# Transformer forward pass with linear attention, routed experts and quaternion mixing

A Trainium2 kernel in raw Bass, and a series of changes to it. Each change is traced through the code, then its result is given.

The kernel keeps the 4096 tokens on chip and runs a first layer stack, a routing stage and a second layer stack, each as separate programs for the engines, ordered by semaphores. In each stack, steps are given a place on a common time line, and `pipeline.run` emits them for the first layer, for a `Fori` loop over the middle layers and for the last layer (in the first stack each such layer is one batch). Within a step, `before(name)` is the number of steps of that name that stand earlier, and most waits compare a semaphore with such a count. In the second layer tiles of 512 tokens stand 8 places apart, and the routed blocks of 256 rows stand 64/12 places apart. `LNB` serves the normalisations, `banks[4]` the block transposes and down products, and `banks[6]` and `banks[7]` the projections guarded by `banks_free`.

## The inputs

The reference program's inputs, by name, type and shape:

~~~text
L0_attn_x: float32 [4, 1024, 128]
L0_attn_Wqkv: float32 [128, 384]
L0_attn_bqkv: float32 [384]
L0_attn_Wg: float32 [128, 341]
L0_attn_bg: float32 [341]
L0_attn_Wu: float32 [128, 341]
L0_attn_bu: float32 [341]
L0_attn_Wd: float32 [341, 128]
L0_attn_bd: float32 [128]
L0_attn_g1: float32 [128]
L0_attn_b1: float32 [128]
L0_attn_g2: float32 [128]
L0_attn_b2: float32 [128]
L0_ffn_Wg: float32 [8, 128, 512]
L0_ffn_Wu: float32 [8, 128, 512]
L0_ffn_Wd: float32 [8, 512, 128]
L1_attn_ln1_w: float32 [4, 128]
L1_attn_ln1_b: float32 [4, 128]
L1_attn_attn_w: float32 [4, 128, 384]
L1_attn_attn_b: float32 [4, 384]
L1_attn_aproj_w: float32 [4, 128, 128]
L1_attn_aproj_b: float32 [4, 128]
L1_attn_ln2_w: float32 [4, 128]
L1_attn_ln2_b: float32 [4, 128]
L1_attn_fc_w: float32 [4, 128, 512]
L1_attn_fc_b: float32 [4, 512]
L1_attn_mproj_w: float32 [4, 512, 128]
L1_attn_mproj_b: float32 [4, 128]
L1_ffn_conf_w: float32 [8, 128]
L1_ffn_conf_b: float32 [8]
L1_ffn_gate_w: float32 [8, 512, 128]
L1_ffn_up_w: float32 [8, 512, 128]
L1_ffn_down_w: float32 [8, 128, 512]
L1_ffn_wealth: float32 [8]
~~~

## The kernel

This version passes the check below. Parts that the changes do not touch are left out, as marked.

~~~python
from contextlib import ExitStack
import numpy as np
import concourse.bass as bass
from concourse import mybir
F32 = mybir.dt.float32
F32R = mybir.dt.float32r
ALU = mybir.AluOpType
ACT = mybir.ActivationFunctionType
AX = mybir.AxisListType
P = 128
TOK = 4096
TILE = 512
GROUPS = TILE // P
SEQ = 1024
BATCHES = TOK // SEQ
HALVES = SEQ // TILE
TILES = TOK // TILE
EXPERTS = 8
FF = 512
CHUNKS = FF // P
H0 = 341
H0_ROWS = [min(P, H0 - P * c) for c in range(3)]
LAYERS = 4
BLOCK = 256
BLOCKS = 2 * TOK // BLOCK + EXPERTS - 1
NG = TOK // P
EPS = 1e-5
ATTN_EPS = 1e-6
ROUND = 12582912.0
TURN = 6.283185
def kernel_program(nc, A):
    with ExitStack() as whole:
        def sem_of(ctx):
            return lambda name: ctx.enter_context(nc.semaphore(name))
        def sb_of(ctx):
            return lambda name, shape, dt=F32: ctx.enter_context(nc.sbuf_tensor(name, shape, dt))
        sb = sb_of(whole)
        X = sb("X", [P, TOK])
# ... lines 39 to 47 left out
        banks = [whole.enter_context(nc.psum_tensor(f"bank{i}", [P, TILE], F32)) for i in range(8)]
        XC = sb("XC", [P, TILE])
        SQ = sb("SQ", [P, TILE])
        XS = sb("XS", [P, TILE])
        HI = sb("HI", [P, TILE], F32R)
        LO = sb("LO", [P, TILE], F32R)
        VAR = sb("VAR", [P, GROUPS])
        RSTD = sb("RSTD", [P, GROUPS])
        RHL = sb("RHL", [P, 2 * GROUPS])
        RT = sb("RT", [2 * GROUPS, P], F32R)
        SH = sb("SH", [P, 4, TILE])
        LNB = banks[5]
        x_first_loaded = sem_of(whole)("x_first_loaded")
        Z = sb("Z", [P, TOK])
        LG = sb("LG", [P, TOK // P, EXPERTS])
        later_loaded = sem_of(whole)("later_loaded")
        LATER = 5
        rows = sb("rows", [P, 3, EXPERTS])
        LC = sb("LC", [P, LAYERS, 16])
        hartley = sb("hartley", [P, P])
        filled = sem_of(whole)("filled")
        xg, yg = (nc.dram_tensor(n, (BLOCKS * BLOCK, P), F32, kind="Internal").ap() for n in ("xg", "yg"))
        def split3(pe, out, w_hi, w_lo, x_hi, x_lo):
            pe.matmul(out, w_hi, x_hi, start=True, stop=False)
            pe.matmul(out, w_lo, x_hi, start=False, stop=False)
            return pe.matmul(out, w_hi, x_lo, start=False, stop=True)
# ... lines 74 to 87 left out
            def at(self, it, n, each=1):
                return it * (self.per * each) + n * each
        def pe_sums(pe, ps, it, n, lhs, col):
            pe.wait_ge(ps.copied, ps.at(it, n + 1))
            for g in range(GROUPS):
                mm = pe.matmul(LNB[:, g:g + 1], lhs[:, g * P:(g + 1) * P], col, start=True, stop=True)
            mm.then_inc(ps.sums_done, 1)
        def act_var(act, ps, it, n, eps_col):
            act.wait_ge(ps.sums_done, ps.at(it, n + 1))
            act.wait_ge(ps.power_step, ps.at(it, n, 3))
            act.activation(VAR[:], LNB[:, 0:GROUPS], ACT.Identity, bias=eps_col).then_inc(ps.var_copied, 1)
        def pool_power(pool, ps, it, n, power):
            pool.wait_ge(ps.var_copied, ps.at(it, n + 1))
            pool.wait_ge(ps.turned, ps.at(it, n))
            pool.wait_ge(ps.power_step, ps.at(it, n, 3))
            pool.tensor_tensor(RSTD[:], VAR[:], power[:], ALU.pow).then_inc(ps.power_step, 1)
            pool.wait_ge(ps.power_step, ps.at(it, n, 3) + 1)
            pool.tensor_tensor(RHL[:, 0:GROUPS].bitcast(F32R), RSTD[:], ones[:], ALU.mult).then_inc(ps.power_step, 1)
            pool.wait_ge(ps.power_step, ps.at(it, n, 3) + 2)
            pool.tensor_tensor(RHL[:, GROUPS:].bitcast(F32R), RSTD[:], RHL[:, 0:GROUPS],
                               ALU.subtract).then_inc(ps.power_step, 1)
        def pe_turn(pe, ps, it, n):
            pe.wait_ge(ps.power_step, ps.at(it, n + 1, 3))
            pe.transpose(LNB[0:2 * GROUPS, P:2 * P], RHL[:], ident[:]).then_inc(ps.turned, 1)
        def act_rows(act, ps, it, n):
            act.wait_ge(ps.turned, ps.at(it, n + 1))
            act.wait_ge(ps.spread, ps.at(it, n))
            act.activation(RT[:], LNB[0:2 * GROUPS, P:2 * P], ACT.Copy).then_inc(ps.rows_copied, 1)
        def pe_spread(pe, ps, it, n):
            pe.wait_ge(ps.rows_copied, ps.at(it, n + 1))
            for g in range(GROUPS):
                mm = pe.matmul(LNB[:, g * P:(g + 1) * P], pick[:, g, :], RT[:], start=True, stop=True)
            mm.then_inc(ps.spread, 1)
        def act_centred(act, ps, it, n):
            act.wait_ge(ps.source_done, ps.at(it, n + 1))
            act.wait_ge(ps.scaled, ps.at(it, n))
            act.activation(XC[:], LNB[:], ACT.Copy)
            act.wait_ge(ps.sums_done, ps.at(it, n))
            act.activation(SQ[:], LNB[:], ACT.Square).then_inc(ps.copied, 1)
# ... lines 127 to 129 left out
            def _(sp):
                for dst, src in ((ident, A["c_ident"]), (centre, A["c_centre"]), (pick_raw, A["c_pick"])):
                    sp.dma_start(dst[:], src).then_inc(loaded, 16)
                sp.dma_start(X[:, 0:SEQ], A["xT"][:, 0:SEQ]).then_inc(x_first_loaded, 16)
                sp.wait_ge(loaded, 48)
            @block.vector
            def _(dve):
                dve.memset(mean_col[:], 1.0 / P)
                dve.memset(ones[:], 1.0)
                dve.memset(eps_col[:], EPS)
                dve.memset(attn_eps_col[:], ATTN_EPS)
                dve.memset(power_half[:], -0.5)
                dve.memset(power_one[:], -1.0).then_inc(made, 1)
                dve.wait_ge(loaded, 48)
                dve.tensor_copy(pick[:], pick_raw[:]).then_inc(made, 1)
                dve.wait_ge(made, 2)
# ... lines 146 to 151 left out
        TOKROWS = sb("TOKROWS", [P, NG, P])
        PLACE = sb("PLACE", [P, 2, NG], mybir.dt.uint32)
        WEIGHT = sb("WEIGHT", [P, 2, NG])
        OWNER = sb("OWNER", [1, BLOCKS + 1], mybir.dt.int32)
# ... lines 156 to 176 left out
    def steps(self, w, layer):
        for name, off, k, seen in self.windows[w]:
            def before(other, seen=seen):
                return seen[other] if isinstance(layer, int) else (layer - w) * self.per_layer[other] + seen[other]
            yield name, layer + off, k, before
    def run(self, engine, body):
        body(0, 0)
        with engine.Fori(1, self.layers - 1) as l:
            body(1, l)
        body(self.layers - 1, self.layers - 1)
def less(n, by):
    return max(n - by, 0) if isinstance(n, int) else n - by
def first_layer_steps():
    span, out = HALVES * EXPERTS * CHUNKS, []
    for b in range(BATCHES):
        def put(place, name, k=0):
            out.append((b * span + place, name, b, k))
        for s in range(span):
            put(s, "expert", s)
        if b == 0:
            put(-0.5, "split_attn")
            for e in range(EXPERTS):
                put(max(4 * e - 6, e - 12), "split", e)
        def scaling(place, kind, h):
            for gap, name in ((0, "centre"), (1.1, "sums"), (2.7, "turn"), (3.7, "spread")):
                put(place + gap, name, (h, kind))
            put(place + 4.3, "end_" + kind, h)
# ... lines 204 to 222 left out
def first_layer(nc, A, sem, sb, ctx, g):
# ... lines 224 to 230 left out
    GUH = sb("GUH", [P, EXPERTS, 2 * FF], F32R)
    GUL = sb("GUL", [P, EXPERTS, 2 * FF], F32R)
    WDH = sb("WDH", [P, EXPERTS, CHUNKS * P], F32R)
    WDL = sb("WDL", [P, EXPERTS, CHUNKS * P], F32R)
    raw = sb("raw0", [P, 2, 3 * FF])
    AW = 3 * P + 2 * H0
    attn_raw = sb("attn_raw", [P, AW])
    AH = sb("AH", [P, AW], F32R)
    AL = sb("AL", [P, AW], F32R)
    WDA = sb("WDA", [P, 3, P])
# ... lines 241 to 244 left out
    NH = sb("NH", [P, HALVES, TILE], F32R)
    NL = sb("NL", [P, HALVES, TILE], F32R)
    KV = sb("KV", [P, HALVES * GROUPS, 2 * P + 2])
    KVS = sb("KVS", [P, P + 2])
    QP = sb("QP", [P, TILE])
    QE = sb("QE", [P, TILE])
    KE = QE[:].rearrange("p (g d) -> p g d", g=GROUPS)
    YA = attn_raw[:, 0:TILE]
    YF = attn_raw[:, TILE:2 * TILE]
# ... lines 254 to 256 left out
    GX = rest[:, 4 * TILE:6 * TILE].rearrange("p (h n) -> p h n", h=HALVES)
    HH = sb("HH", [P, 2, TILE], F32R)
    HL = sb("HL", [P, 2, TILE], F32R)
    STEPS = HALVES * EXPERTS * CHUNKS
    HALF = EXPERTS * CHUNKS
    SMALL = 6
# ... lines 263 to 279 left out
    def x_tile(ap, b, h):
        return ap[:, bass.ds(b * SEQ + h * TILE, TILE)]
    def attn_cols(part, lo):
        w = AL if lo else AH
        return w[:, part * P:(part + 1) * P]
    def ffn2_cols(up, c, lo):
        w = AL if lo else AH
        a = 3 * P + up * H0 + c * P
        return w[:, a:a + H0_ROWS[c]]
# ... lines 289 to 292 left out
        def expert(e):
            if e >= 2:
                sp.wait_ge(lo_split, e - 1)
            sp.dma_start(raw[:, e % 2, :], A["w0_gud"][e]).then_inc(raw_loaded[e % 2], 16)
# ... lines 297 to 316 left out
    def _(act):
        def product_hi(n, k):
            act.wait_ge(h_ready, n + 1)
            act.wait_ge(down_done, less(n, 1))
            act.activation(HH[:, k % 2, :], SH[:, k % 4, :], ACT.Copy).then_inc(hh_done, 1)
        def body(w, layer):
            for name, b, k, before in pipeline.steps(w, layer):
# ... lines 324 to 360 left out
                elif name == "keys":
                    act.wait_ge(kv_biased, 2 * n + 2)
                    act.wait_ge(k_ready, n)
                    act.wait_ge(q_ready, before("query"))
                    act.activation(KE, KV[:, k * GROUPS:(k + 1) * GROUPS, 0:P], ACT.Relu, scale=-1.0).then_inc(k_min, 1)
                    act.wait_ge(k_min, n + 1)
                    act.activation(KE, KE, ACT.Exp, scale=-1.0).then_inc(k_exp, 1)
                elif name == "kv_sum":
                    act.wait_ge(kvs_done, n + 1)
                    act.wait_ge(ps.sums_done, before("sums"))
                    act.activation(KVS[:], banks[6][:, 0:P + 2], ACT.Copy).then_inc(kvs_copied, 1)
                elif name == "query":
# ... lines 373 to 377 left out
                    act.wait_ge(q_copied, n + 1)
                    act.activation(QE[:], QP[:], ACT.Relu, scale=-1.0).then_inc(q_min, 1)
                    act.wait_ge(q_min, n + 1)
                    act.activation(QE[:], QE[:], ACT.Exp, scale=-1.0).then_inc(q_exp, 1)
                elif name == "end_norm1":
                    act.wait_ge(ps.scaled, before("spread"))
                    act.wait_ge(yf_ready, n)
                    act.wait_ge(lo_split, EXPERTS)
                    act.activation(X1, XS[:], ACT.Identity, bias=cols[:, B1:B1 + 1],
                                   scale=cols[:, G1:G1 + 1]).then_inc(x1_ready, 1)
                    act.wait_ge(x1_ready, n + 1)
                    act.wait_ge(gu2_done, 3 * n)
# ... lines 390 to 425 left out
    def _(dve):
        def product_lo(n, k):
            dve.wait_ge(hh_done, n + 1)
            dve.wait_ge(down_done, less(n, 1))
            dve.tensor_tensor(HL[:, k % 2, :], SH[:, k % 4, :], HH[:, k % 2, :].bitcast(F32),
                              ALU.subtract).then_inc(hl_done, 1)
        def add_experts(n, b, h):
            dve.wait_ge(down_done, (n + 1) * HALF)
            dve.scalar_tensor_tensor(x_tile(X, b, h), banks[4][:], cols[:, B2:B2 + 1], x_tile(X, b, h),
                                     ALU.add, ALU.add).then_inc(o_added, 1)
        def body(w, layer):
            for name, b, k, before in pipeline.steps(w, layer):
# ... lines 438 to 446 left out
                elif name == "expert":
# ... lines 448 to 451 left out
                    dve.tensor_tensor(SH[:, k % 4, :], SH[:, k % 4, :], banks[2 + k % 2][:],
                                      ALU.mult).then_inc(h_ready, 1)
                    if w == BATCHES - 1 and k == STEPS - 1:
                        product_lo(n, k)
# ... lines 456 to 466 left out
                elif name == "spread":
# ... lines 468 to 473 left out
                    dve.wait_ge(logits_done, before("logits"))
                    dve.tensor_tensor(XS[:], XC[:], LNB[:], ALU.mult).then_inc(ps.scaled, 1)
                elif name == "keys":
                    for half in range(2):
# ... lines 478 to 485 left out
                    kk = KV[:, k * GROUPS:(k + 1) * GROUPS, 0:P]
                    dve.scalar_tensor_tensor(kk, kk, 0.0, KE, ALU.max, ALU.add).then_inc(k_ready, 1)
                elif name == "query":
                    dve.wait_ge(q_exp, n + 1)
                    dve.scalar_tensor_tensor(QP[:], QP[:], 0.0, QE[:], ALU.max, ALU.add).then_inc(q_ready, 1)
                elif name == "end_attn":
                    dve.wait_ge(attn_lo, 1)
                    dve.wait_ge(ps.scaled, before("spread"))
                    dve.wait_ge(ps.source_done, before("centre"))
                    dve.wait_ge(nl_done, before("end_norm0"))
                    dve.tensor_tensor(YA, NH[:, k, :].bitcast(F32), NL[:, k, :].bitcast(F32), ALU.add).then_inc(ya_step, 1)
                    dve.wait_ge(ya_step, n + 1)
                    dve.tensor_tensor(YA, YA, XS[:], ALU.add).then_inc(ya_ready, 1)
                elif name == "ffn2":
# ... lines 500 to 502 left out
                    dve.scalar_tensor_tensor(H2[0:m, c, :], banks[7][0:m, :], cols[0:m, BU + c:BU + c + 1],
                                             H2[0:m, c, :], ALU.add, ALU.mult).then_inc(h2_ready, 1)
                elif name == "ffn2_add":
                    dve.wait_ge(down2_done, n + 1)
                    dve.wait_ge(ps.source_done, before("centre"))
                    dve.scalar_tensor_tensor(YF, banks[6][:], cols[:, BD:BD + 1], X1,
                                             ALU.add, ALU.add).then_inc(yf_ready, 1)
                elif name == "end_norm2":
                    dve.wait_ge(ps.scaled, before("spread"))
                    dve.wait_ge(x_ready, before("finish"))
                    dve.wait_ge(lo_split, EXPERTS)
                    dve.tensor_scalar(GX[:, k, :], XS[:], cols[:, G2:G2 + 1], None, ALU.mult).then_inc(gx_ready, 1)
        pipeline.run(dve, body)
    @block.tensor
    def _(pe):
        pe.wait_ge(ones_set, 1)
        def down(n, b, k):
            if k < 0:
                b, k = b - 1, k + STEPS
            e, c = k // CHUNKS % EXPERTS, k % CHUNKS
            first, last = k % HALF == 0, k % HALF == HALF - 1
            pe.wait_ge(hl_done, n + 1)
            if first:
                pe.wait_ge(o_added, b * HALVES + k // HALF)
            w_hi, w_lo = (w[:, e, c * P:(c + 1) * P] for w in (WDH, WDL))
            pe.matmul(banks[4][:], w_hi, HH[:, k % 2, :], start=first, stop=False)
            pe.matmul(banks[4][:], w_lo, HH[:, k % 2, :], start=False, stop=False)
            pe.matmul(banks[4][:], w_hi, HL[:, k % 2, :], start=False, stop=last).then_inc(down_done, 1)
        def banks_free(before):
            pe.wait_ge(kv_biased, 2 * before("keys"))
            pe.wait_ge(kvs_copied, before("kv_sum"))
            pe.wait_ge(q_copied, before("query"))
            pe.wait_ge(h2_ready, before("ffn2"))
            pe.wait_ge(yf_ready, before("ffn2_add"))
            pe.wait_ge(logits_copied, before("logits"))
        def body(w, layer):
            for name, b, k, before in pipeline.steps(w, layer):
# ... lines 540 to 559 left out
                elif name == "centre":
# ... lines 561 to 567 left out
                    elif kind in ("norm0", "norm3"):
# ... lines 569 to 572 left out
                        else:
                            pe.wait_ge(g["x_first_loaded"], 16)
                        pe.matmul(LNB[:], centre[:], x_tile(X, b, h), start=True, stop=True).then_inc(ps.source_done, 1)
                    else:
                        pe.wait_ge(ya_ready if kind == "norm1" else yf_ready, tiles)
# ... lines 578 to 632 left out
def routing(nc, A, sem, sb, ctx, g):
    Z, LG, TOKROWS, PLACE, WEIGHT, OWNER, ident, ones, banks, rows = (
        g[k] for k in ("Z", "LG", "TOKROWS", "PLACE", "WEIGHT", "OWNER", "ident", "ones", "banks", "rows"))
    WIDE = [P, NG, EXPERTS]
    TH = sb("TH", WIDE)
    BID = sb("BID", WIDE)
    LEFT = sb("LEFT", WIDE)
    EQ = sb("EQ", WIDE)
    ONE = sb("ONE", [P, 2, NG, EXPERTS])
    ONE1, ONE2 = ONE[:, 0], ONE[:, 1]
    CHOSEN = sb("CHOSEN", [P, EXPERTS, NG])
# ... lines 644 to 647 left out
    CNT = sb("CNT", [P, 2])
    FILL = sb("FILL", [P, EXPERTS])
    END = [sb(f"END{i}", [P, 2 * EXPERTS]) for i in range(2)]
    SLOT = sb("SLOT", [P, EXPERTS, NG])
    PICKED = sb("PICKED", [P, 2, NG, EXPERTS])
    PLACEF = sb("PLACEF", [P, 2, NG])
    PAST = sb("PAST", [1, BLOCKS + 1, EXPERTS])
    OWNERF = sb("OWNERF", [1, BLOCKS + 1])
# ... lines 656 to 661 left out
    def _(sp):
        for dst, src in ((tri, "c_tri"), (btri, "c_btri"), (of_expert, "c_of_expert"), (block_no, "c_block_no")):
            sp.dma_start(dst[:], A[src]).then_inc(tables_loaded, 16)
        sp.wait_ge(tables_loaded, 64)
    @block.scalar
    def _(act):
        act.wait_ge(biased, 1)
        act.activation(TH[:], LG[:], ACT.Tanh, scale=0.5).then_inc(tanh_done, 1)
        for i in range(TILES):
            act.wait_ge(turned, i + 1)
            act.activation(TOKROWS[:, i * GROUPS:(i + 1) * GROUPS, :],
                           banks[i % 4][:].rearrange("p (a n) -> p a n", a=GROUPS), ACT.Copy).then_inc(rows_copied, 1)
            if i == 3:
                act.wait_ge(dif_done, 1)
                act.activation(EX[:], DIF[:], ACT.Exp).then_inc(exp_done, 1)
        act.wait_ge(counted, 1)
        act.activation(CNT[:], banks[6][:, 0:2], ACT.Copy).then_inc(cnt_copied, 1)
    @block.vector
    def _(dve):
        count = [0]
        def link(ins):
            count[0] += 1
            ins.then_inc(chain, 1)
            dve.wait_ge(chain, count[0])
        def wide(ap):
            return ap.unsqueeze(1).broadcast_to(WIDE)
        def deep(ap):
            return ap.unsqueeze(2).broadcast_to(WIDE)
# ... lines 690 to 718 left out
        for i, d in enumerate((1, 2, 4)):
            a, b = END[i % 2], END[(i + 1) % 2]
            link(dve.tensor_tensor(b[:, EXPERTS:], a[:, EXPERTS:], a[:, EXPERTS - d:2 * EXPERTS - d], ALU.add))
        end = END[1]
        link(dve.scalar_tensor_tensor(SLOT[:], end[:, EXPERTS - 1:2 * EXPERTS - 1].unsqueeze(2).broadcast_to([P, EXPERTS, NG]),
                                      float(BLOCK), banks[7][:, 0:EXPERTS * NG].rearrange("p (e j) -> p e j", e=EXPERTS),
                                      ALU.mult, ALU.add))
        link(dve.tensor_tensor(PICKED[:], ONE[:], SLOT[:].rearrange("p e j -> p j e").unsqueeze(1)
                               .broadcast_to([P, 2, NG, EXPERTS]), ALU.mult))
        link(dve.tensor_reduce(PLACEF[:], PICKED[:], AX.X, ALU.add))
        link(dve.tensor_copy(PLACE[:], PLACEF[:]))
        shape = [1, BLOCKS + 1, EXPERTS]
        link(dve.tensor_tensor(PAST[:], block_no[:].unsqueeze(2).broadcast_to(shape),
                               end[0:1, EXPERTS:].unsqueeze(1).broadcast_to(shape), ALU.is_ge))
        link(dve.tensor_reduce(OWNERF[:], PAST[:], AX.X, ALU.add))
        link(dve.tensor_scalar(OWNER[:], OWNERF[:], EXPERTS - 1.0, None, ALU.min))
    @block.tensor
    def _(pe):
        for i in range(TILES):
            if i >= 4:
                pe.wait_ge(rows_copied, i - 3)
            for j in range(GROUPS):
                a = (i * GROUPS + j) * P
                mm = pe.transpose(banks[i % 4][:, j * P:(j + 1) * P], Z[:, a:a + P], ident[:])
            mm.then_inc(turned, 1)
        pe.wait_ge(tables_loaded, 64)
        pe.wait_ge(chosen, 1)
        flat = CHOSEN[:].rearrange("p e j -> p (e j)")
        for i in range(2):
            mm = pe.matmul(banks[6][:, i:i + 1], flat[:, i * P:(i + 1) * P], ones[:, 0:1], start=True, stop=True)
        mm.then_inc(counted, 1)
        pe.wait_ge(cnt_copied, 1)
        for i in range(2):
            pe.matmul(banks[6][:, EXPERTS:2 * EXPERTS], CNT[:, i:i + 1].broadcast_to([P, P]), of_expert[:, i, :],
                      start=(i == 0), stop=(i == 1))
        for i in range(2):
            out = banks[7][:, i * P:(i + 1) * P]
            pe.matmul(out, tri[:], flat[:, i * P:(i + 1) * P], start=True, stop=False)
            mm = pe.matmul(out, CNT[:, i:i + 1].broadcast_to([P, P]), btri[:], start=False, stop=True)
        mm.then_inc(ranked, 1)
def second_layer_steps():
    STEP = 8
    VIEWS = (-3.1874, -2.5549, -2.0769)
    HAM = (1.2016, 1.3304, 1.4713, 1.7902, 2.0678, 3.1057, 3.1425, 3.4623, 3.497, 3.5867, 3.8404, 4.0549, 4.15)
    SCALINGS = {"A": {"centre": -7.9444, "power": -9.4, "scale": -5.0534, "turn": -4.7876, "normed": -4.3571},
                "C": {"centre": 13.2083, "power": 10.0342, "scale": 14.617, "turn": 15.3268, "normed": 15.0921}}
    SINGLE = {"turns": -2.0234, "round": -1.7749, "reduce": -0.8572, "cosines": -0.824, "fold": 5.9099, "freq": 6.6639,
              "gain": 6.8584, "proj": 7.6382, "proj_add": 7.8529, "fc_a": 17.1214, "fc_b": 17.2194, "mproj": 17.3739, "mlp_add": 18.1576}
    BLOCK_STEPS = {"load_block": (-10.3594,), "turn_in": (-0.2134,), "gate_up": (0.5156, 0.9324), "silu": (0.6485, 0.8749),
                   "mult": (1.6328, 2.0928), "down": (3.1392,), "y_out": (3.3593,), "store": (2.0413,)}
    BLOCKS_FROM, BLOCKS_PER_LAYER = 14.0316, 12
    GATHER = 29.5599
    span, out = TILES * STEP, []
    for l in range(LAYERS):
        def put(place, name, k=0):
            out.append((l * span + place, name, l, k))
        for b in range(BLOCKS_PER_LAYER):
            if l * BLOCKS_PER_LAYER + b < BLOCKS:
                for name, places in BLOCK_STEPS.items():
                    for h, place in enumerate(places):
                        put(BLOCKS_FROM + b * span / BLOCKS_PER_LAYER + place, name, (b, h))
        put(-24, "load_attn")
        if l == 0:
            put(0, "load_gain")
            for t in range(TILES):
                put(-6 + t, "scatter", t)
        for place, name in ((-4.8455, "views"), (15.6766, "fc")):
            put(place - 1, "keep_" + name)
            put(place, "prep_" + name)
        put(4.1816, "prep_proj")
        put(9.51, "load_mproj")
        for t in range(TILES):
            a = t * STEP
            for j, place in enumerate(VIEWS):
                put(a + place, "views", (t, j))
            for i, place in enumerate(HAM):
                put(a + place, "ham", (t, i))
            for name, place in SINGLE.items():
                put(a + place, name, t)
            for kind, places in SCALINGS.items():
                for name, place in places.items():
                    put(a + place, name, (t, kind))
            if l == LAYERS - 1:
                g = GATHER + 4 * t
                for name, place in (("gather", 0), ("weigh", 5), ("back", 5.6561), ("merge", 6)):
                    put(g + place, name, t)
                put(max(a + SINGLE["mlp_add"], g + 6) + 4.5353, "out", t)
    return out
def second_layer(nc, A, sem, sb, ctx, g):
    X, Z, ident, centre, LC, hartley = (g[k] for k in ("X", "Z", "ident", "centre", "LC", "hartley"))
    TOKROWS, PLACE, WEIGHT, OWNER = (g[k] for k in ("TOKROWS", "PLACE", "WEIGHT", "OWNER"))
    xg, yg = g["xg"], g["yg"]
    banks, LNB, SQ, XS, SH, RSTD = (g[k] for k in ("banks", "LNB", "SQ", "XS", "SH", "RSTD"))
    W = TILE + 2
    VIEWS = 6
    GU = sb("GU", [P, 2, 2 * FF])
    WD = sb("WD", [P, 2, CHUNKS, P])
    XR = sb("XR", [P, 2, 2, P])
    XT = sb("XT", [P, 2, BLOCK])
    YS = sb("YS", [P, 2, 2, P])
    YR = sb("YR", [P, 2, GROUPS, 2, P])
    YW = sb("YW", [P, 2, GROUPS, P])
    YT = sb("YT", [P, GROUPS, P])
    QRAW = sb("QRAW", [P, VIEWS * P])
    FRAW = sb("FRAW", [P, 4 * P])
    PRAW = sb("PRAW", [P, P])
    LQ = sb("LQ", [P, 16])
    LP = sb("LP", [P, 16])
    LF = sb("LF", [P, 16])
    BIAS = sb("BIAS", [P, 10])
    PB, MB, G1, B1, G2, B2 = 14, 15, 10, 11, 12, 13
    WQ = sb("WQ", [P, VIEWS * P])
    FC = sb("FC", [P, 4 * P])
    ROWS = sb("ROWS", [P, GROUPS, P])
    SS = sb("SS", [P, GROUPS])
    SSE = sb("SSE", [P, GROUPS])
    eps_cols = sb("eps_cols", [P, GROUPS])
    WP = sb("WP", [P, P])
    MP = sb("MP", [P, 4, P])
    GAIN = sb("GAIN", [P, SEQ])
    quarter = sb("quarter", [P, 1])
    rounder = sb("rounder", [P, 1])
    QK = sb("QK", [P, 2, 2, 4, W])
    V = sb("V", [P, 2, 4, W])
    TURNS = sb("TURNS", [P, 3, TILE])
    AM = sb("AM", [P, 4, TILE])
    TA = sb("TA", [P, 4, TILE])
    XG = sb("XG", [P, TILE])
    GE = sb("GE", [P, 4, TILE])
    centred, squared, power_eps, power_done, rows_scaled, turned_back, normed = (
        sem(n) for n in ("centred", "squared", "power_eps", "power_done", "rows_scaled", "turned_back", "normed"))
    const_set, gain_loaded = sem("const_set"), sem("gain_loaded")
# ... lines 851 to 867 left out
    HAM, FOLD = 13, 2
    FREE_QK = 8
    pipeline = Pipeline(second_layer_steps(), LAYERS, TILES * 8, cut=-8.787)
    per_layer = pipeline.per_layer["turn_in"]
    def tile(ap, t):
        return ap[:, t * TILE:(t + 1) * TILE]
    def own(ap):
        return ap[..., 1:TILE + 1]
    def one(l):
        return bass.ds(l, 1)
    def loads(n, k):
        return (n - k % 2) * 8 + 16
# ... lines 880 to 918 left out
    def _(act):
        act.wait_ge(const_set, 1)
        def body(w, layer):
            for name, l, k, before in pipeline.steps(w, layer):
                n = before(name)
                if name == "prep_views":
                    act.wait_ge(attn_loaded, 48 * l + 48)
                    act.wait_ge(q_cols, l + 1)
                    act.wait_ge(view_done, VIEWS * TILES * l)
                    act.activation(WQ[:], QRAW[:], ACT.Copy, scale=LQ[:, G1:G1 + 1]).then_inc(q_scaled, 1)
                elif name == "prep_proj":
                    act.wait_ge(fold_product, l + 1)
                    act.wait_ge(proj_done, TILES * l)
                    act.activation(WP[:], banks[7][:, 0:P], ACT.Copy, scale=1.0 / P).then_inc(fold_copied, 1)
                elif name == "prep_fc":
                    act.wait_ge(attn_loaded, 48 * l + 48)
                    act.wait_ge(f_cols, l + 1)
                    act.wait_ge(fc_done, 4 * TILES * l)
                    act.activation(FC[:], FRAW[:], ACT.Copy, scale=LF[:, G2:G2 + 1]).then_inc(f_scaled, 1)
                elif name == "turn_in":
                    act.wait_ge(x_turned, n + 1)
                    act.wait_ge(up_done, less(2 * n, 2))
                    act.activation(XT[:, k[0] % 2, :], banks[4][:, 0:BLOCK], ACT.Copy).then_inc(xt_copied, 1)
                elif name == "silu":
                    h = k[1]
# ... lines 944 to 964 left out
                elif name == "normed":
                    act.wait_ge(turned_back, n + 1)
                    act.wait_ge(view_done, 2 * before("views"))
                    act.wait_ge(fc_done, 2 * before("fc_a") + 2 * before("fc_b"))
                    act.activation(XS[:], LNB[:], ACT.Copy).then_inc(normed, 1)
                elif name == "views":
                    t, j = k
                    i, views_of = t % 2, l * TILES + t
                    if j == 0:
                        act.wait_ge(ham, less((views_of - 1) * HAM, 0))
                        if t % HALVES:
                            act.wait_ge(view_read, 2 * n)
# ... lines 977 to 990 left out
                elif name == "turns":
                    i = k % 2
                    act.wait_ge(view_read, VIEWS * (n + 1))
                    act.activation(own(QK[:, i, :, 3, :]), own(QK[:, i, :, 0, :]), ACT.Identity, bias=quarter[:],
                                   scale=1.0 / (2 * np.pi))
                    act.activation(own(V[:, i, 3, :]), own(V[:, i, 0, :]), ACT.Identity, bias=quarter[:],
                                   scale=1.0 / (2 * np.pi)).then_inc(turns_done, 1)
                elif name == "round":
                    i = k % 2
# ... lines 1000 to 1003 left out
                elif name == "cosines":
                    i = k % 2
                    act.wait_ge(reduced, n + 1)
                    act.activation(own(QK[:, i, :, 3, :]), TURNS[:, 0:2, :], ACT.Sin, scale=-TURN)
                    act.activation(own(V[:, i, 3, :]), TURNS[:, 2, :], ACT.Sin, scale=-TURN).then_inc(cos_done, 1)
                elif name == "fc_b":
                    act.wait_ge(mp_done, n)
                    act.wait_ge(f_bias, l + 1)
                    for c in range(4):
                        act.wait_ge(fc_done, 4 * n + c + 1)
                        act.activation(GE[:, c, :], banks[6 + c % 2][:], ACT.Gelu,
                                       bias=BIAS[:, VIEWS + c:VIEWS + c + 1]).then_inc(gelu_done, 1)
                elif name == "weigh":
                    i = k % 2
# ... lines 1018 to 1057 left out
    def _(dve):
# ... lines 1059 to 1061 left out
        def pair(ap, a, b):
            return ap[:, a:b + 1:b - a, :]
        def hamilton(n, t, i):
            q = own(QK[:, t % 2, 0, :, :])
            def k_(j):
                return own(QK[:, t % 2, 1, j, :]).unsqueeze(1).broadcast_to([P, 4, TILE])
            base = n * HAM
            ADD, SUB = ALU.add, ALU.subtract
# ... lines 1070 to 1094 left out
        def keep_columns(dve, out, l):
            columns = LC[:, one(l), :].rearrange("p a c -> p (a c)")
            return dve.tensor_tensor(out[:], columns, columns, ALU.max)
        def body(w, layer):
            for name, l, k, before in pipeline.steps(w, layer):
# ... lines 1100 to 1104 left out
                elif name == "prep_views":
                    dve.wait_ge(view_read, VIEWS * TILES * l)
                    dve.wait_ge(q_cols, l + 1)
                    dve.wait_ge(q_products, l + 1)
                    dve.tensor_tensor(BIAS[:, 0:VIEWS], banks[6][:, 0:VIEWS], LQ[:, 0:VIEWS], ALU.add).then_inc(q_bias, 1)
                elif name == "prep_proj":
                    dve.wait_ge(proj_added, TILES * l)
# ... lines 1112 to 1117 left out
                elif name == "prep_fc":
                    dve.wait_ge(gelu_done, 4 * TILES * l)
                    dve.wait_ge(f_cols, l + 1)
                    dve.wait_ge(f_products, l + 1)
                    dve.tensor_tensor(BIAS[:, VIEWS:], banks[6][:, 0:4], LF[:, 6:10], ALU.add).then_inc(f_bias, 1)
                elif name == "mult":
                    h = SH[:, k[0] % 2 * 2 + k[1], :]
                    dve.wait_ge(silu_done, n + 1)
                    dve.wait_ge(up_done, n + 1)
                    dve.tensor_tensor(h, h, banks[2 + k[1]][:], ALU.mult).then_inc(h_ready, 1)
                elif name == "turns":
                    dve.wait_ge(edge_done, n + 1)
                    dve.wait_ge(view_read, (n + 1) * VIEWS)
                    zero = QK[:, k % 2, :, 0, :]
                    dve.tensor_tensor(own(QK[:, k % 2, :, 1, :]), own(zero), zero[..., 0:TILE],
# ... lines 1133 to 1143 left out
                elif name == "fold":
                    dve.wait_ge(ham, (n + 1) * HAM)
                    dve.tensor_tensor(TA[:, 0:3:2, :], TA[:, 0:3:2, :], TA[:, 1:4:2, :], ALU.add).then_inc(fold_step, 1)
                    dve.wait_ge(fold_step, n * FOLD + 1)
                    dve.wait_ge(proj_done, n)
                    dve.tensor_tensor(XG[:], TA[:, 0, :], TA[:, 2, :], ALU.subtract).then_inc(fold_step, 1)
                elif name == "gain":
                    dve.wait_ge(gain_loaded, 16)
                    dve.wait_ge(freq_done, n + 1)
                    s = (k % HALVES) * TILE
                    dve.tensor_tensor(XG[:], banks[6][:], GAIN[:, s:s + TILE], ALU.mult).then_inc(gained, 1)
                elif name == "proj_add":
                    dve.wait_ge(proj_done, n + 1)
# ... lines 1157 to 1177 left out
    def _(pe):
        def banks_free(before):
            pe.wait_ge(view_read, 2 * before("views"))
            pe.wait_ge(gained, before("gain"))
            pe.wait_ge(proj_added, before("proj_add"))
            pe.wait_ge(mlp_added, before("mlp_add"))
            pe.wait_ge(gelu_done, 4 * before("fc_b"))
            pe.wait_ge(q_bias, before("prep_views"))
            pe.wait_ge(f_bias, before("prep_fc"))
            pe.wait_ge(fold_copied, before("prep_proj"))
        def body(w, layer):
            for name, l, k, before in pipeline.steps(w, layer):
                n = before(name)
                if name == "prep_views":
                    pe.wait_ge(attn_loaded, 48 * l + 48)
                    pe.wait_ge(q_cols, l + 1)
                    banks_free(before)
                    for i in range(VIEWS):
                        mm = pe.matmul(banks[6][:, i:i + 1], QRAW[:, i * P:(i + 1) * P], LQ[:, B1:B1 + 1], start=True, stop=True)
                    mm.then_inc(q_products, 1)
                elif name == "prep_fc":
                    pe.wait_ge(attn_loaded, 48 * l + 48)
                    pe.wait_ge(f_cols, l + 1)
                    banks_free(before)
                    for i in range(4):
                        mm = pe.matmul(banks[6][:, i:i + 1], FRAW[:, i * P:(i + 1) * P],
                                       LF[:, B2:B2 + 1], start=True, stop=True)
                    mm.then_inc(f_products, 1)
                elif name == "prep_proj":
                    pe.wait_ge(attn_loaded, 48 * l + 48)
                    banks_free(before)
                    pe.matmul(banks[7][:, 0:P], hartley[:], PRAW[:], start=True, stop=True).then_inc(fold_product, 1)
                elif name == "turn_in":
                    i = k[0] % 2
                    pe.wait_ge(block_loaded[i], loads(n, k[0]) * 3)
                    pe.wait_ge(xt_copied, n)
                    pe.wait_ge(y_copied, before("y_out"))
                    for j in range(2):
                        mm = pe.transpose(banks[4][:, j * P:(j + 1) * P], XR[:, i, j, :], ident[:])
                    mm.then_inc(x_turned, 1)
                elif name == "gate_up":
                    i, h = k[0] % 2, k[1]
                    pe.wait_ge(xt_copied, l * per_layer + k[0] + 1)
                    for bank, ready, at, done in ((h, silu_done, 0, gate_done), (2 + h, h_ready, FF, up_done)):
                        pe.wait_ge(ready, less(n, 1))
                        for c in range(2):
                            a = at + (2 * h + c) * P
                            mm = pe.matmul(banks[bank][:, c * BLOCK:(c + 1) * BLOCK], GU[:, i, a:a + P], XT[:, i, :],
                                           start=True, stop=True)
                        mm.then_inc(done, 1)
                elif name == "down":
                    i = k[0] % 2
                    pe.wait_ge(h_ready, 2 * n + 2)
                    pe.wait_ge(y_copied, n)
                    pe.wait_ge(xt_copied, before("turn_in"))
                    for j in range(2):
                        for c in range(CHUNKS):
                            a = c % 2 * BLOCK + j * P
                            mm = pe.matmul(banks[4][:, BLOCK + j * P:BLOCK + (j + 1) * P], SH[:, 2 * i + c // 2, a:a + P],
                                           WD[:, i, c, :], start=(c == 0), stop=(c == CHUNKS - 1))
                    mm.then_inc(down_done, 1)
                elif name == "back":
                    pe.wait_ge(weighed, k + 1)
                    pe.wait_ge(merged, k)
                    pe.wait_ge(y_copied, BLOCKS)
                    for j in range(GROUPS):
                        mm = pe.transpose(banks[4][:, j * P:(j + 1) * P], YT[:, j, :], ident[:])
                    mm.then_inc(y_turned, 1)
                elif name == "centre":
                    t, kind = k
                    pe.wait_ge(normed, n)
                    if kind == "C":
                        pe.wait_ge(proj_added, TILES * l + t + 1)
                    elif w or l:
                        pe.wait_ge(mlp_added, TILES * (l - 1) + t + 1)
                    for i in range(GROUPS):
                        a = t * TILE + i * P
                        mm = pe.matmul(LNB[:, i * P:(i + 1) * P], Z[:, a:a + P], centre[:], start=True, stop=True)
                    mm.then_inc(centred, 1)
                elif name == "turn":
                    pe.wait_ge(rows_scaled, n + 1)
                    for i in range(GROUPS):
                        mm = pe.transpose(LNB[:, i * P:(i + 1) * P], ROWS[:, i, :], ident[:])
                    mm.then_inc(turned_back, 1)
                elif name == "views":
                    t, j = k
                    pe.wait_ge(normed, before("normed"))
                    pe.wait_ge(q_scaled, l + 1)
                    banks_free(before)
                    for i in range(2):
                        a = (2 * j + i) * P
                        pe.matmul(banks[6 + i][:], WQ[:, a:a + P], XS[:], start=True, stop=True).then_inc(view_done, 1)
                elif name == "freq":
                    pe.wait_ge(fold_step, FOLD * (n + 1))
                    banks_free(before)
                    pe.matmul(banks[6][:], hartley[:], XG[:], start=True, stop=True).then_inc(freq_done, 1)
                elif name == "proj":
                    pe.wait_ge(gained, n + 1)
                    pe.wait_ge(fold_copied, l + 1)
                    banks_free(before)
                    pe.matmul(banks[7][:], WP[:], XG[:], start=True, stop=True).then_inc(proj_done, 1)
                elif name in ("fc_a", "fc_b"):
                    pe.wait_ge(normed, before("normed"))
                    pe.wait_ge(f_scaled, l + 1)
                    banks_free(before)
# ... lines 1283 to 1299 left out
    def cas(n):
        a = 2 * np.pi * np.outer(np.arange(n), np.arange(n)) / n
        return np.cos(a) + np.sin(a)
# ... lines 1303 to 1324 left out
def _layout(i):
    a = {k: np.asarray(v) for k, v in i.items()}
    heads, dims = 16, 8
    head_before = (np.arange(heads) - 1) % heads
    def views(x):
        x = x.reshape(*x.shape[:-1], heads, 3, dims)
        parts = [x[..., j, :] for j in range(3)]
        parts += [p[..., head_before, :] for p in parts]
        return [p.reshape(*p.shape[:-2], P) for p in parts]
# ... lines 1334 to 1365 left out
def kernel(**inputs):
# ... lines 1367 to 1370 left out
    for name, a in {**_layout(inputs), **_constants()}.items():
        a = np.ascontiguousarray(a)
        arrays[f"in_{name}"] = a
        A[name] = nc.dram_tensor(f"in_{name}", a.shape, mybir.dt.from_np(a.dtype), kind="ExternalInput").ap()
    A["outT"] = nc.dram_tensor("outT", (P, TOK), F32, kind="ExternalOutput").ap()
# ... lines 1376 to 1379 left out
~~~

## The check

Each version is built for the chip and then run in the instruction-level simulator with its race detector on. The run must end, and the outputs must be finite and agree with the reference within bounds. A version can fail by a data race (a PSUM bank conflict among them), a semaphore race, a deadlock, NaN or inf, wrong values, a read of memory that it has not written, or a refusal by the build. The simulator fills memory that was never written with NaN and refuses most reads of bytes that still belong to an earlier tile.

## Change 1, to the kernel above

~~~diff
--- before.py
+++ after.py
@@ -1229,7 +1229,6 @@
                     i = k[0] % 2
                     pe.wait_ge(h_ready, 2 * n + 2)
                     pe.wait_ge(y_copied, n)
-                    pe.wait_ge(xt_copied, before("turn_in"))
                     for j in range(2):
                         for c in range(CHUNKS):
                             a = c % 2 * BLOCK + j * P
~~~

The change removes the tensor engine's wait on `xt_copied` from the `down` step, which writes the upper half of `banks[4]`. Two things are to be checked: whether an earlier wait in `gate_up` already puts every issued `turn_in` copy into `XT` ahead of `down`, and whether no later block's `turn_in` precedes `down` in the tensor engine's order.

In `turn_in` of block b in layer l the tensor engine transposes into the lower half of `banks[4]`. The scalar engine copies `banks[4][:, 0:BLOCK]` into `XT` with `.then_inc(xt_copied, 1)`. Both `gate_up` steps of that block hold `pe.wait_ge(xt_copied, l * per_layer + k[0] + 1)`. With 12 blocks per layer this asks for 12l + b + 1 copies, which is every copy through block b. `gate_up` stands at 0.5156 and 0.9324, `down` at 3.1392. The page "TensorE: Matmul & The Clock Gate" of the Trainium skill says that matmuls start in program order, so `down` runs behind that wait.

Blocks stand 64/12 = 5.333 apart, so the next block's `turn_in` is at 5.333 - 0.2134 = 5.12, after `down`. Hence `before("turn_in")` at `down` is also 12l + b + 1, the number that `gate_up` has already waited for. The deleted line could never hold the engine. No copy into `XT` is outstanding when `down` writes, and `pe.wait_ge(y_copied, n)` still orders it against earlier results.

Verdict: it passes the check.

Result: the version passed the check.

## Change 2, to the kernel above

This one passes the check and is taken as given; a later change starts from it.

~~~diff
--- before.py
+++ after.py
@@ -758,16 +758,16 @@
         mm.then_inc(ranked, 1)
 def second_layer_steps():
     STEP = 8
-    VIEWS = (-3.1874, -2.5549, -2.0769)
-    HAM = (1.2016, 1.3304, 1.4713, 1.7902, 2.0678, 3.1057, 3.1425, 3.4623, 3.497, 3.5867, 3.8404, 4.0549, 4.15)
-    SCALINGS = {"A": {"centre": -7.9444, "power": -9.4, "scale": -5.0534, "turn": -4.7876, "normed": -4.3571},
-                "C": {"centre": 13.2083, "power": 10.0342, "scale": 14.617, "turn": 15.3268, "normed": 15.0921}}
-    SINGLE = {"turns": -2.0234, "round": -1.7749, "reduce": -0.8572, "cosines": -0.824, "fold": 5.9099, "freq": 6.6639,
-              "gain": 6.8584, "proj": 7.6382, "proj_add": 7.8529, "fc_a": 17.1214, "fc_b": 17.2194, "mproj": 17.3739, "mlp_add": 18.1576}
-    BLOCK_STEPS = {"load_block": (-10.3594,), "turn_in": (-0.2134,), "gate_up": (0.5156, 0.9324), "silu": (0.6485, 0.8749),
-                   "mult": (1.6328, 2.0928), "down": (3.1392,), "y_out": (3.3593,), "store": (2.0413,)}
-    BLOCKS_FROM, BLOCKS_PER_LAYER = 14.0316, 12
-    GATHER = 29.5599
+    VIEWS = (-2.6, -2.3, -2.0)
+    HAM = (0.0, 0.6, 1.0, 1.3, 1.6, 2.2, 2.6, 2.9, 3.5, 3.7, 3.9, 4.1, 4.4)
+    SCALINGS = {"A": {"centre": -6.9, "power": -6.3, "scale": -5.5, "turn": -4.6, "normed": -4.0},
+                "C": {"centre": 12.1, "power": 12.7, "scale": 13.5, "turn": 14.4, "normed": 15.0}}
+    SINGLE = {"turns": -1.8, "round": -1.4, "reduce": -0.9, "cosines": -0.6, "fold": 5.0, "freq": 6.05,
+              "gain": 6.6, "proj": 7.2, "proj_add": 7.8, "fc_a": 16.0, "fc_b": 16.6, "mproj": 17.6, "mlp_add": 18.4}
+    BLOCK_STEPS = {"load_block": (-9.0,), "turn_in": (-0.9,), "gate_up": (0.0, 1.0), "silu": (0.7, 1.7),
+                   "mult": (1.2, 2.2), "down": (3.2,), "y_out": (4.0,), "store": (4.4,)}
+    BLOCKS_FROM, BLOCKS_PER_LAYER = 14.0, 12
+    GATHER = 30.0
     span, out = TILES * STEP, []
     for l in range(LAYERS):
         def put(place, name, k=0):
@@ -782,11 +782,11 @@
             put(0, "load_gain")
             for t in range(TILES):
                 put(-6 + t, "scatter", t)
-        for place, name in ((-4.8455, "views"), (15.6766, "fc")):
+        for place, name in ((-5.27, "views"), (14.9, "fc")):
             put(place - 1, "keep_" + name)
             put(place, "prep_" + name)
-        put(4.1816, "prep_proj")
-        put(9.51, "load_mproj")
+        put(4.2, "prep_proj")
+        put(12.28, "load_mproj")
         for t in range(TILES):
             a = t * STEP
             for j, place in enumerate(VIEWS):
~~~

## Change 3, on top of change 2

This one passes the check and is taken as given; a later change starts from it.

~~~diff
--- before.py
+++ after.py
@@ -800,9 +800,9 @@
                     put(a + place, name, (t, kind))
             if l == LAYERS - 1:
                 g = GATHER + 4 * t
-                for name, place in (("gather", 0), ("weigh", 5), ("back", 5.6561), ("merge", 6)):
+                for name, place in (("gather", 0), ("weigh", 5), ("back", 5.5), ("merge", 6)):
                     put(g + place, name, t)
-                put(max(a + SINGLE["mlp_add"], g + 6) + 4.5353, "out", t)
+                put(max(a + SINGLE["mlp_add"], g + 6) + 0.1, "out", t)
     return out
 def second_layer(nc, A, sem, sb, ctx, g):
     X, Z, ident, centre, LC, hartley = (g[k] for k in ("X", "Z", "ident", "centre", "LC", "hartley"))
@@ -1229,7 +1229,6 @@
                     i = k[0] % 2
                     pe.wait_ge(h_ready, 2 * n + 2)
                     pe.wait_ge(y_copied, n)
-                    pe.wait_ge(xt_copied, before("turn_in"))
                     for j in range(2):
                         for c in range(CHUNKS):
                             a = c % 2 * BLOCK + j * P
~~~

## Change 4, on top of change 3

~~~diff
--- before.py
+++ after.py
@@ -762,8 +762,8 @@
     HAM = (0.0, 0.6, 1.0, 1.3, 1.6, 2.2, 2.6, 2.9, 3.5, 3.7, 3.9, 4.1, 4.4)
     SCALINGS = {"A": {"centre": -6.9, "power": -6.3, "scale": -5.5, "turn": -4.6, "normed": -4.0},
                 "C": {"centre": 12.1, "power": 12.7, "scale": 13.5, "turn": 14.4, "normed": 15.0}}
-    SINGLE = {"turns": -1.8, "round": -1.4, "reduce": -0.9, "cosines": -0.6, "fold": 5.0, "freq": 6.05,
-              "gain": 6.6, "proj": 7.2, "proj_add": 7.8, "fc_a": 16.0, "fc_b": 16.6, "mproj": 17.6, "mlp_add": 18.4}
+    SINGLE = {"turns": -1.8, "round": -1.4, "reduce": -0.9, "cosines": -0.6, "fold": 5.0, "freq": 5.6,
+              "gain": 6.2, "proj": 6.8, "proj_add": 7.4, "fc_a": 15.6, "fc_b": 16.2, "mproj": 17.2, "mlp_add": 18.2}
     BLOCK_STEPS = {"load_block": (-9.0,), "turn_in": (-0.9,), "gate_up": (0.0, 1.0), "silu": (0.7, 1.7),
                    "mult": (1.2, 2.2), "down": (3.2,), "y_out": (4.0,), "store": (4.4,)}
     BLOCKS_FROM, BLOCKS_PER_LAYER = 14.0, 12
@@ -1229,6 +1229,7 @@
                     i = k[0] % 2
                     pe.wait_ge(h_ready, 2 * n + 2)
                     pe.wait_ge(y_copied, n)
+                    pe.wait_ge(xt_copied, before("turn_in"))
                     for j in range(2):
                         for c in range(CHUNKS):
                             a = c % 2 * BLOCK + j * P
~~~

The change moves the steps from `freq` to `mlp_add` earlier by 0.2 to 0.45 and restores the `xt_copied` wait in `down`. Two things are to be checked: whether `gain` has read the `freq` product in `banks[6]` before the next tile's `views` write that bank, and whether `XS` holds the C-kind result throughout `fc_a` and `fc_b`.

`freq` writes all 512 columns of `banks[6]`, and the vector engine reads them in `gain` after `dve.wait_ge(freq_done, n + 1)`. The new places are 8t + 5.6 for `freq` and 8t + 6.2 for `gain`. The next tile's `views`, at -2.6, -2.3 and -2.0 from 8(t + 1), fall at 8t + 5.4, 5.7 and 6.0. Two of them stand between `freq` and `gain`.

At the one at 5.7, `banks_free` waits `gained` for `before("gain")`. The current tile's `gain` comes later in the list, so for the first tile that count is 0. The other counts concern other products. The tensor engine therefore goes from `freq` to a matmul into `banks[6 + i][:]` with i = 0, with nothing ordering it against the read in `gain`. The PSUM page of the Trainium skill counts a matmul write and a vector read of one bank and quadrant at once as a collision. `gain` can also multiply a view product.

`XS` itself holds: kind C's `normed` is at 15.0, `fc_a` and `fc_b` at 15.6 and 16.2, and the next `normed` at 20.0. The unordered access to `banks[6]` is a data race.

Verdict: it fails with a data race.

Result: the version failed with a data race.

~~~text
PsumBankConflict: PSUM bank conflict (core 0): DVE READ(bank6) and the earlier PE WRITE(bank6) both use PSUM bank 6, partitions 0-31, and nothing orders them: the earlier instruction is PE instruction #3129 and engine DVE is only synchronized with PE instructions through #3128. Two engines may not access one 2048-byte PSUM bank within the same 32-partition quadrant at the same time, reads included and whether or not their bytes overlap (here partitions 0-127 on PE and 0-127 on DVE): the bank is one single-ported RAM per partition and the hardware does not arbitrate. On trn2 the NEFF runs to completion and NRT reports TRAINIUM_NC_ERROR_TYPE_PSUM_COLLISION (NRT_EXEC_COMPLETED_WITH_ERR, code 1004), a colliding read can return corrupted data and a colliding Activation or DVE write is mostly dropped; measured for every pairing of a PE write, an Activation read or write and a DVE read or write in one block, clean across quadrants and across banks. Order the two with a semaphore wait, or put them on different banks. (neuron-cc's scheduler fences such pairs, in a pass concourse does not run; Tile serializes the accesses to each PSUM bank.)
[cut]
~~~

## Change 5, to the kernel above

This one passes the check and is taken as given; later changes start from it.

~~~diff
--- before.py
+++ after.py
@@ -782,11 +782,11 @@
             put(0, "load_gain")
             for t in range(TILES):
                 put(-6 + t, "scatter", t)
-        for place, name in ((-4.8455, "views"), (15.6766, "fc")):
+        for place, name in ((-5.27, "views"), (14.9, "fc")):
             put(place - 1, "keep_" + name)
             put(place, "prep_" + name)
-        put(4.1816, "prep_proj")
-        put(9.51, "load_mproj")
+        put(4.2, "prep_proj")
+        put(12.28, "load_mproj")
         for t in range(TILES):
             a = t * STEP
             for j, place in enumerate(VIEWS):
@@ -800,9 +800,9 @@
                     put(a + place, name, (t, kind))
             if l == LAYERS - 1:
                 g = GATHER + 4 * t
-                for name, place in (("gather", 0), ("weigh", 5), ("back", 5.6561), ("merge", 6)):
+                for name, place in (("gather", 0), ("weigh", 5), ("back", 5.5), ("merge", 6)):
                     put(g + place, name, t)
-                put(max(a + SINGLE["mlp_add"], g + 6) + 4.5353, "out", t)
+                put(max(a + SINGLE["mlp_add"], g + 6) + 0.1, "out", t)
     return out
 def second_layer(nc, A, sem, sb, ctx, g):
     X, Z, ident, centre, LC, hartley = (g[k] for k in ("X", "Z", "ident", "centre", "LC", "hartley"))
~~~

## Change 6, on top of change 5

~~~diff
--- before.py
+++ after.py
@@ -1229,7 +1229,6 @@
                     i = k[0] % 2
                     pe.wait_ge(h_ready, 2 * n + 2)
                     pe.wait_ge(y_copied, n)
-                    pe.wait_ge(xt_copied, before("turn_in"))
                     for j in range(2):
                         for c in range(CHUNKS):
                             a = c % 2 * BLOCK + j * P
~~~

The change deletes the `xt_copied` wait that the tensor engine makes in `down` before accumulating into `banks[4]`. Two things are to be checked: whether the `xt_copied` wait in `gate_up` covers the same `turn_in` copies in every window, the `Fori` body included, and whether `turn_in` and `down` keep alternating per block so that no unread transpose shares the bank.

`steps` yields `layer + off` as l, so l names the block's own layer in whichever window the step falls. `gate_up` waits `xt_copied` for `l * per_layer + k[0] + 1`, which is 12l + b + 1. In the `Fori` body `before` adds `(layer - w) * self.per_layer[other]`, so the deleted count also grows by 12 per trip. In the last layer the three blocks reach 37, 38 and 39, and 39 equals `BLOCKS`. In every window the earlier wait covers each copy through block b.

Within a block the tensor engine meets `turn_in` at -0.2134, `gate_up` at 0.5156 and 0.9324, then `down` at 3.1392. The next block's `turn_in` is at 5.333 - 0.2134 = 5.12. Exactly one `turn_in` thus stands between successive `down` steps, and `before("turn_in")` at `down` is 12l + b + 1, the number already waited for. The copy of `banks[4][:, 0:BLOCK]` has raised `xt_copied` before `gate_up` passes. No later transpose has been issued when `down` writes columns 256 to 511 of that bank.

Verdict: it passes the check.

Result: the version passed the check.
